# A change to a kernel

A Trainium2 kernel in raw Bass. Each change is traced through the code before it is run; then its result is given, and at the end why.

## The inputs

From the reference program:

~~~python
kernel_name = 'mk_sandwich_d4_jaxref_r8_0198a7'
~~~

The reference program's inputs, by name, type and shape:

~~~text
L0_attn_x: float32 [8, 256, 128]
L0_attn_w_q: float32 [128, 1024]
L0_attn_w_k: float32 [128, 1024]
L0_attn_w_v: float32 [128, 2048]
L0_attn_w_a: float32 [128, 16]
L0_attn_w_b: float32 [128, 16]
L0_attn_w_g: float32 [128, 2048]
L0_attn_w_out: float32 [2048, 128]
L0_attn_A_log: float32 [16]
L0_attn_dt_bias: float32 [16]
L0_attn_conv_q: float32 [1024, 4]
L0_attn_conv_k: float32 [1024, 4]
L0_attn_conv_v: float32 [2048, 4]
L0_attn_norm_w: float32 [128]
L0_ffn_wqkv: float32 [2, 128, 1536]
L0_ffn_q_scale: float32 [2, 64]
L0_ffn_k_scale: float32 [2, 64]
L0_ffn_wo: float32 [2, 512, 128]
L0_ffn_ln_g: float32 [2, 128]
L0_ffn_ln_b: float32 [2, 128]
L0_ffn_w1: float32 [2, 128, 682]
L0_ffn_b1: float32 [2, 682]
L0_ffn_w2: float32 [2, 341, 128]
L0_ffn_b2: float32 [2, 128]
L1_attn_W1_q: float32 [64, 256]
L1_attn_W2_q: float32 [64, 256]
L1_attn_W1_k: float32 [64, 128]
L1_attn_W2_k: float32 [64, 128]
L1_attn_Wv: float32 [128, 128]
L1_attn_bv: float32 [128]
L1_attn_Wo: float32 [128, 128]
L1_attn_bo: float32 [128]
L1_ffn_w1_w: float32 [512, 128]
L1_ffn_w1_s: float32 [512]
L1_ffn_w2_w: float32 [512, 128]
L1_ffn_w2_s: float32 [512]
L1_ffn_h1_w: float32 [512, 512]
L1_ffn_h1_s: float32 [512]
L1_ffn_h2_w: float32 [512, 512]
L1_ffn_h2_s: float32 [512]
L1_ffn_w3_w: float32 [128, 512]
L1_ffn_w3_s: float32 [128]
L2_attn_Wq: float32 [128, 1024]
L2_attn_Wk: float32 [128, 1024]
L2_attn_Wv: float32 [128, 1024]
L2_attn_Wo: float32 [1024, 128]
L2_ffn_gate_W: float32 [128, 8]
L2_ffn_gate_b: float32 [8]
L2_ffn_expert_W: float32 [8, 128, 128]
L2_ffn_expert_b: float32 [8, 128]
L3_attn_ln1_w: float32 [128]
L3_attn_ln1_b: float32 [128]
L3_attn_ln2_w: float32 [128]
L3_attn_ln2_b: float32 [128]
L3_attn_m1_W_in: float32 [512, 128]
L3_attn_m1_conv_w: float32 [256, 4]
L3_attn_m1_conv_b: float32 [256]
L3_attn_m1_W_xp: float32 [136, 256]
L3_attn_m1_W_dt: float32 [256, 8]
L3_attn_m1_dt_b: float32 [256]
L3_attn_m1_A_log: float32 [256, 64]
L3_attn_m1_D: float32 [256]
L3_attn_m1_W_out: float32 [128, 256]
L3_attn_m2_W_in: float32 [512, 128]
L3_attn_m2_conv_w: float32 [256, 4]
L3_attn_m2_conv_b: float32 [256]
L3_attn_m2_W_xp: float32 [136, 256]
L3_attn_m2_W_dt: float32 [256, 8]
L3_attn_m2_dt_b: float32 [256]
L3_attn_m2_A_log: float32 [256, 64]
L3_attn_m2_D: float32 [256]
L3_attn_m2_W_out: float32 [128, 256]
L3_ffn_w_gate: int32 [384, 128]
L3_ffn_w_up: int32 [384, 128]
L3_ffn_w_down: int32 [128, 384]
~~~

## The kernel

This version passes the check below. Parts that the changes do not touch are left out, as marked.

~~~python
from contextlib import ExitStack
import concourse.bass as bass
from concourse import mybir
F32 = mybir.dt.float32
BF16 = mybir.dt.bfloat16
I32 = mybir.dt.int32
ALU = mybir.AluOpType
ACT = mybir.ActivationFunctionType
AXX = mybir.AxisListType.X
P = 128
B, T, D = 8, 256, 128
NT = B * T // P
TPB = T // P
# ... lines 14 to 17 left out
        self.nc, self.dram, self.parts, self.cleared = nc, dram, 0, []
        sb = lambda name, shape, dt=F32: ctx.enter_context(nc.sbuf_tensor(name, shape, dt))
        self.banks = ctx.enter_context(nc.psum_tensor("banks", [P, 8, 512], F32))
        self.bank = [self.banks[:, i, :] for i in range(8)]
        self.X = sb("residual", [P, NT, D])
        self.Y = sb("block_out", [P, NT, D])
        self.HT = sb("norm_featmajor", [P, B, PAD + T])
        self.H = sb("norm", [P, NT, D])
        self.ident = sb("ident", [P, P])
class Part:
# ... lines 28 to 33 left out
    def sb(self, name, shape, dt=F32):
        return self.ctx.enter_context(self.nc.sbuf_tensor(f"{name}_{self.id}", shape, dt))
    def sem(self, name):
        self.sems.append(self.nc.alloc_semaphore(f"{name}_{self.id}"))
        return self.sems[-1]
# ... lines 39 to 50 left out
def load_residual(k):
    nc = k.nc
    with Part(k) as p:
        loaded = p.sem("loaded")
        with nc.Block() as block:
            @block.sync
            def _(sp):
                sp.dma_start(k.X[:], k.dram["x"]).then_inc(loaded, 16)
                sp.dma_start(k.ident[:], k.dram["ident"]).then_inc(loaded, 16)
# ... lines 60 to 63 left out
def store_residual(k):
    nc = k.nc
    with Part(k) as p:
        stored = p.sem("stored")
# ... lines 68 to 72 left out
def layer_norm_steps(nc, dve, src, stats, mv, rstd, var_ready, rstd_ready, r, apply):
    HALF = NT // 2
# ... lines 75 to 88 left out
def normalise(k, add_y=False, make_ht=True, src=None, affine=None, norm=True, meanwhile=None):
# ... lines 90 to 92 left out
    with Part(k) as p:
# ... lines 94 to 97 left out
        H = k.H
        var_ready, rstd_ready = p.sem("var"), p.sem("rstd")
        tile_ready, h_ready, turned = p.sem("tile"), p.sem("h"), p.sem("turned")
# ... lines 101 to 156 left out
def ffn_ternary(k, add_y):
# ... lines 158 to 160 left out
    with Part(k) as p:
# ... lines 162 to 168 left out
        loaded, w3_loaded = p.sem("loaded"), p.sem("w3_loaded")
        pair, gated, prod = p.sem("pair"), p.sem("gated"), p.sem("prod")
        lin = [p.sem("lin1"), p.sem("lin2")]
        gelu = [p.sem("gelu1"), p.sem("gelu2")]
        down, out = p.sem("down"), p.sem("out")
        def weights(sp):
# ... lines 175 to 178 left out
            sp.dma_start(s3[:], k.dram["l1f_s3"].partition_broadcast(P)).then_inc(w3_loaded, 16)
        normalise(k, add_y, meanwhile=weights)
        with nc.Block() as block:
# ... lines 182 to 207 left out
            def _(act):
                act.wait_ge(loaded, 48)
                with act.Fori(0, NCH) as c:
                    for ob in range(KB):
                        act.wait_ge(pair, c * KB + ob + 1)
                        nc.scalar.activation(gate[:, ob, :], k.bank[ob][:], ACT.Silu,
                                             scale=sc[:, 0, ob:ob + 1]).then_inc(gated, 1)
                    for l in range(2):
                        for ob in range(KB):
                            act.wait_ge(lin[l], c * KB + ob + 1)
                            nc.scalar.activation(hid[l + 1][:, ob, :], k.bank[4 * l + ob][:], ACT.Gelu,
                                                 scale=sc[:, 2 + l, ob:ob + 1]).then_inc(gelu[l], 1)
            @block.vector
            def _(dve):
                dve.sem_inc(out, 1)
# ... lines 223 to 234 left out
def ffn_int8(k, add_y):
# ... lines 236 to 239 left out
    with Part(k) as p:
# ... lines 241 to 244 left out
        loaded, scaled = p.sem("loaded"), p.sem("scaled")
        pair, gated, prod, down, out = p.sem("pair"), p.sem("gated"), p.sem("prod"), p.sem("down"), p.sem("out")
# ... lines 247 to 250 left out
        with nc.Block() as block:
# ... lines 252 to 277 left out
            def _(dve):
                dve.sem_inc(out, 1)
# ... lines 280 to 289 left out
def lay_out_experts(i, d, np):
    E = 8
# ... lines 292 to 297 left out
def ffn_experts(k, add_y):
# ... lines 299 to 301 left out
    with Part(k) as p:
# ... lines 303 to 305 left out
        S, M, W, V = (p.sb(n, [P, NT, E]) for n in ("score", "mask", "weight", "tmp"))
# ... lines 307 to 309 left out
        AT = p.sb("weighted_act", [P, 2, E, D])
# ... lines 311 to 315 left out
        loaded, gates, clipped, exped = p.sem("loaded"), p.sem("gates"), p.sem("clipped"), p.sem("exped")
        weighed, w_turned, wt_ready = p.sem("weighed"), p.sem("w_turned"), p.sem("wt_ready")
        experts, staged, biases, biased = p.sem("experts"), p.sem("staged"), p.sem("biases"), p.sem("biased")
        taken_dve, taken_act, summed, added = p.sem("taken_dve"), p.sem("taken_act"), p.sem("summed"), p.sem("added")
# ... lines 320 to 324 left out
        def weights(sp):
            sp.dma_start(gw[:], k.dram["l2f_gw"]).then_inc(loaded, 16)
            sp.dma_start(gb[:], k.dram["l2f_gb"].partition_broadcast(P)).then_inc(loaded, 16)
            sp.dma_start(ew[:], k.dram["l2f_ew"]).then_inc(loaded, 16)
            sp.dma_start(iota[:], k.dram["iota8"].partition_broadcast(P)).then_inc(loaded, 16)
            sp.dma_start(eb[:], k.dram["l2f_eb"]).then_inc(loaded, 16)
        normalise(k, add_y, meanwhile=weights)
        with nc.Block() as block:
            @block.tensor
            def _(pe):
# ... lines 335 to 353 left out
                nc.tensor.transpose(turned, W[:].rearrange("p t e -> p (t e)"), k.ident[:]).then_inc(w_turned, 1)
# ... lines 355 to 363 left out
            def _(act):
                def weigh(t):
# ... lines 366 to 370 left out
                    for e in range(E):
                        src = ZS[:, t, e] if t < STAGED else by_expert(pair(t))[:, e]
                        i = nc.scalar.activation(AT[:, n % 2, e], src, ACT.Identity, scale=W[:, t, e:e + 1])
                    i.then_inc(taken_act, 1)
                def bias(n):
                    act.wait_ge(biases, n + 1)
                    nc.scalar.activation(BS[:, FOUR * n:FOUR * (n + 1), :], bias_bank(n).rearrange("p (t d) -> p t d", d=D),
                                         ACT.Copy).then_inc(biased, 1)
                act.wait_ge(experts, 1)
                nc.scalar.activation(ZS[:, 0], by_expert(pair(0)), ACT.Copy).then_inc(staged, 1)
                act.wait_ge(clipped, 1)
                nc.scalar.activation(W[:], S[:], ACT.Exp).then_inc(exped, 1)
                for t in range(1, STAGED):
                    act.wait_ge(experts, t + 1)
                    nc.scalar.activation(ZS[:, t], by_expert(pair(t)), ACT.Copy).then_inc(staged, 1)
                act.wait_ge(w_turned, 1)
                nc.scalar.activation(WT[:], turned, ACT.Copy).then_inc(wt_ready, 1)
# ... lines 388 to 397 left out
            def _(pool):
                v = nc.gpsimd
                def add_bias(t):
                    pool.wait_ge(biased, t // FOUR + 1)
                    pool.wait_ge(summed, t // 2 + 1)
                    v.tensor_tensor(k.Y[:, t], k.Y[:, t], BS[:, t], ALU.add)
                def add_up(t):
# ... lines 405 to 413 left out
                    v.tensor_tensor(k.Y[:, t], ES[:], BS[:, t], ALU.add)
# ... lines 415 to 418 left out
            def _(dve):
# ... lines 420 to 428 left out
                v.tensor_tensor(S[:], S[:], over(r[:], E), ALU.subtract).then_inc(clipped, 1)
# ... lines 430 to 473 left out
                def add_up(t):
                    n = t // 2
                    v.tensor_reduce(k.Y[:, t], DT[:, n % 3].rearrange("p e d -> p d e"), AXX, ALU.add).then_inc(summed, 1)
# ... lines 477 to 483 left out
def lay_out_flash(i, d, np):
    for n in "qkv":
        d[f"l2a_w{n}"] = i[f"L2_attn_W{n}"]
    d["l2a_wo"] = by_blocks(i["L2_attn_Wo"])
    d["l2a_forget"] = np.tile(np.array([-3e38, 0, 0, 0], np.float32), 4)
    d["l2a_keep"] = np.tile(np.array([0, 1, 1, 1], np.float32), 4)
def flash_attn(k, add_y):
    nc, H, DK, NJ = k.nc, 16, 64, 4
    C = H * DK
    CB = C // P
    HG = 4
    units = [(g, t) for g in range(H // HG) for t in range(TPB)]
    NU = len(units)
# ... lines 497 to 539 stand in the diff
                    if n > 0 or not isinstance(b, int) or b > 0:
                        pe.wait_ge(projected, b * 12 + n)
                    o = k.bank[7]
                    if n < 8:
                        for h in range(2):
                            c = n % 4 * 2 + h
                            i = nc.tensor.matmul(o[:, h * T:(h + 1) * T], w["qk"[n // 4]][:, c * P:(c + 1) * P], xb[:],
                                                 start=True, stop=True)
                    else:
                        t, h = (n - 8) // 2, (n - 8) % 2
                        i = nc.tensor.matmul(o, xb[:, t * P:(t + 1) * P], w["v"][:, h * 512:(h + 1) * 512],
                                             start=True, stop=True)
                    i.then_inc(proj, 1)
                def score(b, slot, u):
                    g, t = units[u]
                    s = u % 2
                    if u == 0:
                        pe.wait_ge(projected, b * 12 + 8)
                    pe.wait_ge(shifted, b * NU + u + 1)
                    for h in range(HG):
                        c, r = (g * HG + h) // 2, (g * HG + h) % 2 * DK
                        i = nc.tensor.matmul(k.bank[2 * s + h % 2][:, h // 2 * T:(h // 2 + 1) * T],
                                             qk2[r:r + DK, slot, 0, c, t * P:(t + 1) * P], qk2[r:r + DK, slot, 1, c, :],
                                             start=True, stop=True)
                    i.then_inc(scores, 1)
                def turn(b, u):
                    s = u % 2
                    pe.wait_ge(weighted, b * NU + u + 3)
                    pe.wait_ge(pt_ready, b * NU + u + 1)
                    for h in range(HG):
                        for kt in range(TPB):
                            n = h * TPB + kt
                            i = nc.tensor.transpose(k.bank[4 + n // 4][:, n % 4 * P:(n % 4 + 1) * P],
                                                    SW[:, s, h, kt * P:(kt + 1) * P], k.ident[:])
                    i.then_inc(turned, 1)
                def values(b, slot, u):
                    g, t = units[u]
                    s = u % 2
# ... lines 578 to 593 stand in the diff
                            project(behind, 1 - slot, FILLS[u][0])
                        if u + 2 < NU:
                            score(b, slot, u + 2)
                        elif more:
                            score(behind, 1 - slot, u + 2 - NU)
                        if more and len(FILLS[u]) > 1:
                            project(behind, 1 - slot, FILLS[u][1])
# ... lines 601 to 629 stand in the diff
                act.sem_inc(heads_out, 1)
                def read_out(b, slot, n):
                    act.wait_ge(proj, b * 12 + n + 1)
                    nc.scalar.activation(dest(slot, n), k.bank[7], ACT.Copy).then_inc(projected, 1)
                def evacuate(b, u):
                    s = u % 2
                    act.wait_ge(turned, b * NU + u + 3)
                    for h in range(2):
                        i = nc.scalar.activation(PT[:, s, 4 * h:4 * h + 4, :],
                                                 k.bank[4 + h][:].rearrange("p (a q) -> p a q", q=P), ACT.Copy)
                    i.then_inc(pt_ready, 1)
# ... lines 641 to 674 stand in the diff
                with pool.Fori(0, B) as b:
                    for u in range(NU):
                        s = u % 2
                        pool.wait_ge(w_ready, b * NU + u + 1)
                        pool.wait_ge(turned, b * NU + u + 1)
                        nc.gpsimd.tensor_tensor(SW[:, s].rearrange("p h (j t) -> p (h j) t", j=NJ),
                                                S[:, s].rearrange("p h (j t) -> p (h j) t", j=NJ),
                                                over(f[:, s, :], T // NJ), ALU.mult).then_inc(weighted, 1)
            @block.vector
            def _(dve):
# ... lines 685 to 692 stand in the diff
                    for h in range(2):
                        vv.tensor_reduce(bm[:, s, 8 * h:8 * h + 8], k.bank[2 * s + h][:].rearrange("p (a t) -> p a t", a=8),
                                         AXX, ALU.max)
# ... lines 696 to 706 stand in the diff
                                             k.bank[2 * s + h][:].rearrange("p (a t) -> p a t", a=8),
                                             over(m[:, s, 8 * h:8 * h + 8], T // NJ), ALU.subtract)
                    i.then_inc(shifted, 1)
                def weigh(b, u):
# ... lines 711 to 732 stand in the diff
                    for u in range(NU):
                        if u + 1 < NU:
                            shift(b, u + 1)
# ... lines 736 to 741 stand in the diff
def lay_out_plucker(i, d, np):
    wq = [i["L1_attn_W1_q"].T, i["L1_attn_W2_q"].T]
    d["l1a_wx"] = np.concatenate([wq[0][:D], wq[1][:D], i["L1_attn_W1_k"].T, i["L1_attn_W2_k"].T,
                                  i["L1_attn_Wv"].T], 1)
    d["l1a_wprev"] = np.concatenate([wq[0][D:], wq[1][D:]], 1)
    d["l1a_wo"] = i["L1_attn_Wo"].T
    d["l1a_bias"] = np.stack([i["L1_attn_bv"], i["L1_attn_bo"]])
    d["causal"] = np.triu(np.ones((P, P), np.float32))
def plucker_attn(k, add_y):
    nc, H, LC = k.nc, 16, 6
# ... lines 752 to 755 left out
    with Part(k) as p:
        wx, wprev, wo = p.sb("wx", [P, 4 * 64 + D]), p.sb("wprev", [P, 2 * 64]), p.sb("wo", [P, D])
# ... lines 758 to 761 left out
        HALF, STEP = H // 2, P + DH
        v = p.sb("v_spread", [P, TPB * H * P + P // 2])
        v_of = lambda kt, h: v[:, (kt * H + h) * P:(kt * H + h + 1) * P]
        diagonal = lambda kt, a: v[:, (kt * H + a * HALF) * P:(kt * H + a * HALF) * P + HALF * STEP].rearrange(
# ... lines 766 to 770 left out
        E = p.sb("probs", [P, 2, 4, T + P])
        rsum = p.sb("rsum", [P // 2, 2, T])
        OT = p.sb("heads_out_featmajor", [P, T])
        loaded, xb_ready, proj = p.sem("loaded"), p.sem("xb_ready"), p.sem("proj")
        sq_ready, norm_ready, lines_ready = p.sem("sq_ready"), p.sem("norm_ready"), p.sem("lines_ready")
        turned, t_act, t_dve = p.sem("turned"), p.sem("t_act"), p.sem("t_dve")
        scores, exped, masked, heads = p.sem("scores"), p.sem("exped"), p.sem("masked"), p.sem("heads")
        ot_ready, final, done = (p.sem(n) for n in ("ot_ready", "final", "done"))
        zeroed, v_ready = p.sem("zeroed"), p.sem("v_ready")
        out_bank = lambda a: k.bank[6 + a][:, 0:T]
        def weights(sp):
            sp.dma_start(wx[:], k.dram["l1a_wx"]).then_inc(loaded, 16)
            sp.dma_start(wprev[:], k.dram["l1a_wprev"]).then_inc(loaded, 16)
            sp.dma_start(wo[:], k.dram["l1a_wo"]).then_inc(loaded, 16)
            sp.dma_start(bias[:], k.dram["l1a_bias"].partition_broadcast(P)).then_inc(loaded, 16)
            sp.dma_start(causal[:], k.dram["causal"]).then_inc(loaded, 16)
        normalise(k, add_y, meanwhile=weights)
        with nc.Block() as block:
            @block.tensor
            def _(pe):
                pe.wait_ge(loaded, 80)
                def out_of(pe, b, g):
                    s, a = g % 2, g // 2
                    pe.wait_ge(masked, b * G + g + 1)
                    if g == 0 and not (isinstance(b, int) and b == 0):
                        pe.wait_ge(ot_ready, 2 * b)
                    if g == 2 and not (isinstance(b, int) and b == 0):
                        pe.wait_ge(done, b)
# ... lines 799 to 811 left out
                def turn_lines(b):
                    pe.wait_ge(lines_ready, b + 1)
                    for n in range(4):
                        for g in range(G):
                            i = nc.tensor.transpose(k.bank[n][:, g * P:(g + 1) * P],
                                                    qk[:, n // 2, n % 2, 4 * g:4 * g + 4, :].rearrange("p h c -> p (h c)"),
                                                    k.ident[:])
                        i.then_inc(turned, 1)
                def score(b, g):
# ... lines 821 to 825 left out
                    for kt in range(TPB):
                        for r in range(4):
                            rows = slice(SLOT * r, SLOT * (r + 1))
                            i = nc.tensor.matmul(k.bank[r][:, kt * T:kt * T + (T - kt * P)],
                                                 qkT[rows, 1, g, kt * P:(kt + 1) * P], qkT[rows, 0, g, kt * P:T],
                                                 start=True, stop=True)
                    i.then_inc(scores, 1)
                def last_projection(b):
                    pe.wait_ge(ot_ready, 2 * b + 2)
                    for t in range(TPB):
                        i = nc.tensor.matmul(k.bank[7][:, 256 + t * D:256 + (t + 1) * D], OT[:, t * P:(t + 1) * P], wo[:],
                                             start=True, stop=True)
                    i.then_inc(final, 1)
                def batch(b, behind, before):
                    turn_lines(b)
                    if behind is not None:
                        pe.wait_ge(v_ready, b + 1)
                        project(pe, behind)
                    if before is not None:
                        last_projection(before)
                    score(b, 0)
                    for g in range(1, G):
                        score(b, g)
                        out_of(pe, b, g - 1)
                    out_of(pe, b, G - 1)
                project(pe, 0)
                batch(0, 1, None)
                with pe.Fori(1, B - 1) as b:
                    batch(b, b + 1, b - 1)
                batch(B - 1, None, B - 2)
                last_projection(B - 1)
            @block.scalar
            def _(act):
                with act.Fori(0, B) as b:
                    for n in (0, 2):
                        act.wait_ge(turned, b * 4 + n + 1)
                        nc.scalar.activation(qkT[:, n // 2, :, 0:P], k.bank[n].rearrange("p (g t) -> p g t", g=G),
                                             ACT.Copy).then_inc(t_act, 1)
                    for g in range(G):
# ... lines 865 to 868 left out
                        nc.scalar.activation(E[:, s], k.banks[:, 0:4, 0:T + P], ACT.Exp, scale=LC ** -0.5).then_inc(exped, 1)
# ... lines 870 to 885 left out
            def _(dve):
# ... lines 887 to 889 left out
                def load_x(b):
                    vv.tensor_copy(xb[:], k.HT[:, bass.ds(b, 1), PAD - 1:PAD + T].rearrange("p a t -> p (a t)")).then_inc(xb_ready, 1)
# ... lines 892 to 932 left out
                def mask(b, g):
                    dve.wait_ge(exped, b * G + g + 1)
                    for c in (0, T):
                        at = E[:, g % 2, :, c:c + P]
                        i = vv.tensor_tensor(at, at, across(causal[:], 4), ALU.mult)
                    i.then_inc(masked, 1)
                def divide(b, a):
# ... lines 940 to 942 left out
                    vv.tensor_tensor(OT[a * P // 2:(a + 1) * P // 2, :], out_bank(a)[0:P // 2, :], rsum[:, a],
                                     ALU.mult).then_inc(ot_ready, 1)
                def add_bias(b):
                    dve.wait_ge(final, b + 1)
                    vv.tensor_tensor(k.Y[:, bass.ds(b * TPB, TPB), :], k.bank[7][:, 256:512].rearrange("p (t d) -> p t d", d=D),
                                     across(bias[:, 1, :], TPB), ALU.add).then_inc(done, 1)
                def batch(b, behind, before):
                    if behind is not None:
                        load_x(behind)
                    spread(b)
                    for n in (1, 3):
                        dve.wait_ge(turned, b * 4 + n + 1)
                        vv.tensor_copy(qkT[:, n // 2, :, P:T], k.bank[n].rearrange("p (g t) -> p g t", g=G)).then_inc(t_dve, 1)
                    if before is not None:
                        divide(before, 1)
                    if behind is not None:
                        points(behind)
                    mask(b, 0)
                    if behind is not None:
                        norms(behind)
                    if before is not None:
                        add_bias(before)
                    mask(b, 1)
                    mask(b, 2)
                    mask(b, 3)
                    divide(b, 0)
                    if behind is not None:
                        lines(behind)
# ... lines 971 to 1018 left out
def shift_tokens(k, shifted, affine, l):
    nc, HALF = k.nc, D // 2
    with Part(k) as p:
        mats = p.sb("shift", [P, 2, P])
        loaded, moved = p.sem("loaded"), p.sem("moved")
        with nc.Block() as block:
            @block.sync
            def _(sp):
                sp.dma_start(mats[:], k.dram["l0f_shift"]).then_inc(loaded, 16)
                sp.dma_start(affine[:], k.dram[f"l0f_ln{l}"].partition_broadcast(P)).then_inc(loaded, 16)
# ... lines 1029 to 1044 left out
def window_attention_layer(k, l, add_y):
    nc, H, DK, HALF = k.nc, 8, 64, 32
    CB, HG, NU, W0, W1 = H * DK // P, 4, 2, P, 192
    with Part(k) as p:
        wqkv, wo = p.sb("wqkv", [P, 3 * 512]), p.sb("wo", [P, CB, D])
# ... lines 1050 to 1058 left out
        S = p.sb("scores", [P, 2, HG, W0 + W1])
        E = p.sb("probs", [P, 2, HG, W0 + T])
# ... lines 1061 to 1063 left out
        O = p.sb("heads_out", [P, TPB, 512])
        OT = p.sb("heads_out_featmajor", [P, CB, T])
# ... lines 1066 to 1069 left out
        q = {n: p.sem(n) for n in names}
        hout = k.bank[7].rearrange("p (t h d) -> p t h d", t=TPB, h=HG)
        def weights(sp):
            sp.dma_start(wqkv[:], k.dram[f"l0f_wqkv{l}"]).then_inc(q["loaded"], 16)
            sp.dma_start(wo[:], k.dram[f"l0f_wo{l}"]).then_inc(q["loaded"], 16)
            sp.dma_start(qks[:], k.dram[f"l0f_qks{l}"].partition_broadcast(P)).then_inc(q["loaded"], 16)
# ... lines 1076 to 1085 left out
        with nc.Block() as block:
            @block.tensor
            def _(pe):
                pe.wait_ge(q["loaded"], 80)
                def score(b, u):
                    for h in range(HG):
                        hd = HG * u + h
# ... lines 1093 to 1103 left out
                def heads_of(b, u):
                    pe.wait_ge(q["pt_act"], (b * NU + u) * 2 + 2)
                    pe.wait_ge(q["pt_dve"], b * NU + u + 1)
                    pe.wait_ge(q["heads_out"], b * NU + u + 1)
# ... lines 1108 to 1122 left out
                def batch(b, behind):
                    pe.wait_ge(q["rotated"], b + 1)
                    pe.wait_ge(q["y_added"], b + 1)
                    for n in range(4):
                        for c in range(CB):
                            i = nc.tensor.transpose(k.bank[n][:, c * P:(c + 1) * P],
                                                    qk[:, n % 2, n // 2].rearrange("p h d -> p (h d)")[:, c * P:(c + 1) * P],
                                                    k.ident[:])
                        i.then_inc(q["turned"], 1)
                    if behind is not None:
                        project(behind, 0)
                    pe.wait_ge(q["t_act"], b * 2 + 2)
                    pe.wait_ge(q["t_dve"], b * 2 + 2)
                    score(b, 0)
                    if behind is not None:
                        project(behind, 1)
                        pe.wait_ge(q["read_out"], behind * TPB + 2)
                    pe.wait_ge(q["s_read"], b * NU + 1)
                    score(b, 1)
                    turn(b, 0)
                    pe.wait_ge(q["s_read"], b * NU + NU)
                    turn(b, 1)
                    pe.wait_ge(q["v_moved"], b + 1)
                    heads_of(b, 0)
                    heads_of(b, 1)
                    pe.wait_ge(q["heads_out"], b * NU + NU + 1)
                    for n in range(CB * TPB):
                        c, t = n // TPB, n % TPB
                        i = nc.tensor.transpose(k.bank[n // 4][:, n % 4 * P:(n % 4 + 1) * P], O[:, t, c * P:(c + 1) * P],
                                                k.ident[:])
                    i.then_inc(q["o_turned"], 1)
                    pe.wait_ge(q["ot_ready"], b + 1)
                    for t in range(TPB):
                        for c in range(CB):
                            i = nc.tensor.matmul(k.bank[2][:, t * D:(t + 1) * D], OT[:, c, t * P:(t + 1) * P], wo[:, c, :],
                                                 start=c == 0, stop=c == CB - 1)
                    i.then_inc(q["final"], 1)
# ... lines 1160 to 1165 left out
            def _(act):
                def read_out(b, t):
                    act.wait_ge(q["proj"], b * TPB + t + 1)
                    nc.scalar.activation(raw[:, t], k.banks[:, 4:7, :], ACT.Copy).then_inc(q["read_out"], 1)
                def batch(b, behind):
                    if not isinstance(b, int) or b > 0:
                        act.wait_ge(q["heads"], b * NU)
                    act.wait_ge(q["read_out"], b * TPB + TPB)
                    nc.scalar.activation(v[:], raw[:, :, 2, :], ACT.Copy).then_inc(q["v_moved"], 1)
                    for n in (0, 2):
                        act.wait_ge(q["turned"], b * 4 + n + 1)
                        nc.scalar.activation(qkT[:, n // 2, :, 0:P], k.bank[n].rearrange("p (c t) -> p c t", c=CB),
                                             ACT.Copy).then_inc(q["t_act"], 1)
                    if behind is not None:
                        act.wait_ge(q["v_moved"], b + 1)
                        act.wait_ge(q["rotated"], b + 1)
                        for t in range(TPB):
                            read_out(behind, t)
                    for u in range(NU):
                        act.wait_ge(q["maxed"], b * NU + u + 1)
                        for h in range(HG):
                            for t in range(TPB):
                                src = S[:, u, h, 0:W0] if t == 0 else S[:, u, h, W0:]
                                dst = E[:, u, h, 0:W0] if t == 0 else E[:, u, h, W0 + T - W1:]
                                i = nc.scalar.activation(dst, src, ACT.Exp, scale=8.0, bias=mx[:, u, h, t:t + 1],
                                                         accum_out=rs[:, u, h, t:t + 1])
                        i.then_inc(q["exped"], 1)
                    for u in range(NU):
                        for n in (0, 1):
                            act.wait_ge(q["p_turned"], (b * NU + u) * 3 + n + 1)
                            nc.scalar.activation(ET[:, u, 4 * n:4 * n + 4, :], k.bank[TB[u] + n].rearrange("p (a t) -> p a t", t=P),
                                                 ACT.Copy).then_inc(q["pt_act"], 1)
                    act.wait_ge(q["o_turned"], b + 1)
                    for n in range(2):
                        i = nc.scalar.activation(OT[:, 2 * n:2 * n + 2, :], k.bank[n].rearrange("p (c t) -> p c t", t=T), ACT.Copy)
                    i.then_inc(q["ot_ready"], 1)
# ... lines 1202 to 1229 left out
            def _(dve):
                vv = nc.vector
                dve.sem_inc(q["heads_out"], 1)
                dve.sem_inc(q["y_added"], 1)
# ... lines 1234 to 1280 left out
                def out(b, u):
                    dve.wait_ge(q["heads"], b * NU + u + 1)
                    vv.reciprocal(rs[:, u], rs[:, u])
                    dve.drain()
                    for t in range(TPB):
                        i = vv.tensor_tensor(O[:, t, u * 256:(u + 1) * 256].rearrange("p (h d) -> p h d", d=DK),
                                             hout[:, t], over(rs[:, u, :, t], DK), ALU.mult)
                    i.then_inc(q["heads_out"], 1)
                def batch(b, behind):
                    if behind is not None:
                        load_x(behind)
                    for n in (1, 3):
                        dve.wait_ge(q["turned"], b * 4 + n + 1)
                        vv.tensor_copy(qkT[:, n // 2, :, P:T], k.bank[n].rearrange("p (c t) -> p c t", c=CB)).then_inc(q["t_dve"], 1)
                    for u in range(NU):
                        banded(b, u)
                        if behind is not None:
                            norms(behind, u)
                    for u in range(NU):
                        copy_turned(b, u)
                    out(b, 0)
                    if behind is not None:
                        normalised(behind)
                    out(b, 1)
                    if behind is not None:
                        rotated(behind)
                    dve.wait_ge(q["final"], b + 1)
                    y = k.Y[:, bass.ds(b * TPB, TPB), :]
                    vv.tensor_tensor(y, k.bank[2][:, 0:TPB * D].rearrange("p (t d) -> p t d", d=D), y, ALU.add).then_inc(q["y_added"], 1)
                    dve.drain()
# ... lines 1311 to 1318 left out
def window_ffn_layer(k, l):
    nc, KB, CH = k.nc, 3, 512
    NCH, bpc = B * T // CH, CH // T
    with Part(k) as p:
# ... lines 1323 to 1326 left out
        loaded, pair, gated, prod, down, out = (p.sem(n) for n in ("loaded", "pair", "gated", "prod", "down", "out"))
# ... lines 1328 to 1391 left out
def gated_delta(k, add_y):
    normalise(k, add_y)
    nc, H, DK, DV, HG = k.nc, 16, 64, 128, 4
    NG = H // HG
# ... lines 1396 to 1398 left out
    LAG, DEPTH, RING, BK, BLOCKS = 2, 4, 4, 16, 8
    with Part(k) as p:
        wq, wk, wv = p.sb("wq", [P, KD]), p.sb("wk", [P, KD]), p.sb("wv", [P, VD])
        wg, wout = p.sb("wg", [P, VD]), p.sb("wout", [P, H, D])
        tri, hide, ident = p.sb("tri", [P, 2, P]), p.sb("hide", [P, P], BF16), p.sb("ident_bf16", [P, P], BF16)
# ... lines 1404 to 1409 left out
        AT, PT = p.sb("A_turned", [P, RING, TPB, HG, P]), p.sb("QK_turned", [P, RING, TPB, HG, P])
# ... lines 1411 to 1415 left out
        snb, sp, rq2 = (p.sb(n, [P, RING, TPB, HG]) for n in ("minus_beta_k", "beta_k", "q_power"))
# ... lines 1417 to 1420 left out
        wd, S = p.sb("weighted", [P, HG, DV]), p.sb("state", [P, 2, DV])
# ... lines 1422 to 1434 left out
        def quads(eng, step, start):
            at = lambda b, hg: (b * NG + hg, b, hg)
# ... lines 1437 to 1450 left out
        with nc.Block() as block:
# ... lines 1452 to 1474 left out
            def _(pe):
                mm, tr = nc.tensor.matmul, nc.tensor.transpose
                hd = lambda bank, h: k.bank[bank][:, h * P:(h + 1) * P]
# ... lines 1478 to 1630 left out
                def out(a, e, c):
                    qe, b, hg = e
                    wait(pe, "yT", 2 * qe + c + 1)
                    if c == 0:
                        wait(pe, "gate", 2 * qe + 2)
                        if a is not None:
                            wait(pe, "vtok", 2 * a[0] + 2)
                    else:
                        wait(pe, "done", 2 * qe + 1)
                        if a is not None:
                            wait(pe, "conv", 4 * a[0] + 2)
                    for h in range(HG):
                        i = mm(k.bank[5][:, 0:D], yT[:, c, h, :], wout[:, hg * HG + h, :], start=h == 0, stop=h == HG - 1)
                    i.then_inc(q["fin"], 1)
# ... lines 1645 to 1706 left out
            def _(act):
# ... lines 1708 to 1746 left out
                def copy_v(a, c):
# ... lines 1748 to 1751 left out
                    for h in range(HG):
                        i = fn(v[:, hg, c, h, :], k.bank[4 + c][:, h * P:(h + 1) * P], ACT.Identity,
                               scale=rn[:, hg, c, HG + h:HG + h + 1])
# ... lines 1755 to 1996 left out
                    vv.tensor_scalar(sp[:, hg], snb[:, hg], -1.0, None, ALU.mult).then_inc(q["sp"], 1)
# ... lines 1998 to 2089 left out
def delta_prologue(k, p, m):
    nc, H, TH = k.nc, 16, NT * 16
    wab, al = p.sb("wab", [P, 2 * H]), p.sb("alog_dtbias", [P, 2, H])
# ... lines 2093 to 2163 left out
                v.tensor_copy(m["ident"][:], k.ident[:])
# ... lines 2165 to 2167 left out
def lay_out_mamba(i, d, np):
    E, N, R = 2 * D, 64, D // 16
# ... lines 2170 to 2189 left out
        loaded = own.sem("loaded")
# ... lines 2191 to 2230 left out
SN, SE = 64, 2
# ... lines 2232 to 2394 left out
def mamba_scan(k, m, mem):
# ... lines 2396 to 2398 left out
    with Part(k) as p:
# ... lines 2400 to 2409 left out
        CBANK, BBANK, ABANK, LEAD, AHEAD = 2, 3, 4, 4, 2
# ... lines 2411 to 2425 left out
        with nc.Block() as block:
# ... lines 2427 to 2533 left out
            def _(dve):
                v = nc.vector
                v.memset(k.banks[:, ABANK:ABANK + 2 * SE, :], 0.0).then_inc(q["da_zeroed"], 1)
                def scan(c, n, s):
# ... lines 2538 to 2543 left out
                    at = ABANK + s % 2 * SE
# ... lines 2545 to 2602 left out
def build_program(nc, dram, todo=None):
# ... lines 2604 to 2638 left out
    dram = {n: nc.dram_tensor(f"in_{n}", a.shape, mybir.dt.from_np(a.dtype), kind="ExternalInput").ap()
            for n, a in arrays.items()}
# ... lines 2641 to 2644 left out
~~~

## The check

Each version is built for the chip and then run in the instruction-level simulator with its race detector on. The run must end, and the outputs must be finite and agree with the reference within bounds. A version can fail by a data race, a semaphore race, a deadlock, NaN or inf, wrong values, a read of memory that it has not written, or a refusal by the build. The simulator fills memory that was never written with NaN and refuses most reads of bytes that still belong to an earlier tile. The race detector takes semaphore waits and drains, with what follows from them, as order. Queue order serves between TensorE's matmuls and transposes, except in the row-tile case below; on another engine it does not order a compute instruction's write after an earlier compute instruction's read, whatever the distance. It also counts as data races, when nothing orders them, two engines on one PSUM bank and 32-partition quadrant, reads included; two matmuls from different row tiles of one tiling mode into one bank and quadrant; and two Pool instructions in which different Q7 cores both read or both write the same 16 partitions, the cores being counted from each operand's start partition. A wait on an engine's compute instruction covers its earlier compute instructions. Most reads of SBUF or PSUM bytes last written under another tensor's name are refused, padding included.

## Change 1, to the kernel above

~~~diff
--- before.py
+++ after.py
@@ -497,43 +497,45 @@
     with Part(k) as p:
         w = {n: p.sb("w" + n, [P, C]) for n in "qkv"}
         wo = p.sb("wo", [P, CB, D])
-        forget, keep = p.sb("forget", [P, 16]), p.sb("keep", [P, 16])
+        forget = p.sb("forget", [P, 16])
         xb = p.sb("x_batch", [P, T])
         qk2 = p.sb("qk_featmajor", [P, 2, 2, CB, T])
         v2 = p.sb("v", [P, 2, TPB, C])
         S = p.sb("probs", [P, 2, HG, T])
         SW = p.sb("weighted", [P, 2, HG, T])
         PT = p.sb("weighted_keymajor", [P, 2, HG * TPB, P])
-        O = p.sb("heads_out", [P, TPB, C])
         OT = p.sb("heads_out_featmajor", [P, CB, T])
         bm, m, al, ls, rs, f = (p.sb(n, [P, 2, 16]) for n in ("bm", "m", "alpha", "l", "rowsum", "f"))
+        later = lambda x, s: x[:, s, :].rearrange("p (h j) -> p h j", j=NJ)[:, :, 1:]
+        sooner = lambda x, s: x[:, s, :].rearrange("p (h j) -> p h j", j=NJ)[:, :, 0:NJ - 1]
         loaded, xb_ready = p.sem("loaded"), p.sem("xb_ready")
         proj, projected = p.sem("proj"), p.sem("projected")
         scores, shifted, exped = p.sem("scores"), p.sem("shifted"), p.sem("exped")
         w_ready, weighted, turned, pt_ready = p.sem("w_ready"), p.sem("weighted"), p.sem("turned"), p.sem("pt_ready")
         heads, heads_out = p.sem("heads"), p.sem("heads_out")
-        o_turned, ot_ready, final, done = p.sem("o_turned"), p.sem("ot_ready"), p.sem("final"), p.sem("done")
+        final = p.sem("final")
         qk_flat = [qk2[:, n].rearrange("p a c t -> p (a c t)") for n in range(2)]
         v_flat = [v2[:, n].rearrange("p a c -> p (a c)") for n in range(2)]
         dest = lambda slot, n: (qk_flat if n < 8 else v_flat)[slot][:, n % 8 * 512:(n % 8 + 1) * 512]
         FILLS = ((0, 1), (2, 3), (4, 5), (6, 7), (8,), (9,), (10,), (11,))
         def batches(eng, batch):
-            with eng.Fori(0, B // 2 - 1) as i:
-                batch(2 * i, 0, 2 * i + 1)
-                batch(2 * i + 1, 1, 2 * i + 2)
-            batch(B - 2, 0, B - 1)
-            batch(B - 1, 1, None)
+            batch(0, 0, 1, None)
+            batch(1, 1, 2, 0)
+            with eng.Fori(1, B // 2 - 1) as i:
+                batch(2 * i, 0, 2 * i + 1, 2 * i - 1)
+                batch(2 * i + 1, 1, 2 * i + 2, 2 * i)
+            batch(B - 2, 0, B - 1, B - 3)
+            batch(B - 1, 1, None, B - 2)
         def weights(sp):
             for n in "qkv":
                 sp.dma_start(w[n][:], k.dram[f"l2a_w{n}"]).then_inc(loaded, 16)
             sp.dma_start(forget[:], k.dram["l2a_forget"].partition_broadcast(P)).then_inc(loaded, 16)
-            sp.dma_start(keep[:], k.dram["l2a_keep"].partition_broadcast(P)).then_inc(loaded, 16)
             sp.dma_start(wo[:], k.dram["l2a_wo"]).then_inc(loaded, 16)
         normalise(k, add_y, meanwhile=weights)
         with nc.Block() as block:
             @block.tensor
             def _(pe):
-                pe.wait_ge(loaded, 96)
+                pe.wait_ge(loaded, 80)
                 def project(b, slot, n):
                     if n == 0:
                         pe.wait_ge(xb_ready, b + 1)
@@ -578,16 +580,23 @@
                     pe.wait_ge(pt_ready, b * NU + u + 2)
                     pe.wait_ge(heads_out, b * NU + u + 1)
                     if u == 0:
-                        pe.wait_ge(done, b + 1)
                         pe.wait_ge(projected, b * 12 + 12)
                     for h in range(HG):
                         hd = g * HG + h
                         at = h % 2 * 2 + h // 2
                         for kt in range(TPB):
-                            i = nc.tensor.matmul(k.bank[6][:, h * DK:(h + 1) * DK], PT[:, s, at * TPB + kt, :],
-                                                 v2[:, slot, kt, hd * DK:(hd + 1) * DK], start=kt == 0, stop=kt == TPB - 1)
+                            i = nc.tensor.matmul(k.bank[6][h % 2 * DK:(h % 2 + 1) * DK, h // 2 * P:(h // 2 + 1) * P],
+                                                 v2[:, slot, kt, hd * DK:(hd + 1) * DK], PT[:, s, at * TPB + kt, :],
+                                                 start=kt == 0, stop=kt == TPB - 1)
                     i.then_inc(heads, 1)
-                def batch(b, slot, behind):
+                def last_projection(b):
+                    pe.wait_ge(heads_out, b * NU + NU + 1)
+                    for t in range(TPB):
+                        for c in range(CB):
+                            i = nc.tensor.matmul(k.bank[6][:, 256 + t * D:256 + (t + 1) * D], OT[:, c, t * P:(t + 1) * P],
+                                                 wo[:, c, :], start=c == 0, stop=c == CB - 1)
+                    i.then_inc(final, 1)
+                def batch(b, slot, behind, before):
                     more = behind is not None
                     for u in range(NU):
                         if more:
@@ -601,29 +610,17 @@
                         turn(b, u)
                         if u > 0:
                             values(b, slot, u - 1)
-                    values(b, slot, NU - 1)
-                    pe.wait_ge(pt_ready, b * NU + NU + 1)
-                    pe.wait_ge(heads_out, b * NU + NU + 1)
-                    if more:
-                        pe.wait_ge(projected, behind * 12 + 12)
-                    for c in range(CB):
-                        for t in range(TPB):
-                            n = c * TPB + t
-                            i = nc.tensor.transpose(k.bank[4 + n // 4][:, n % 4 * P:(n % 4 + 1) * P],
-                                                    O[:, t, c * P:(c + 1) * P], k.ident[:])
-                            if n % 4 == 3:
-                                i.then_inc(o_turned, 1)
-                    pe.wait_ge(ot_ready, b * 4 + 4)
-                    for t in range(TPB):
-                        for c in range(CB):
-                            i = nc.tensor.matmul(k.bank[6][:, t * D:(t + 1) * D], OT[:, c, t * P:(t + 1) * P],
-                                                 wo[:, c, :], start=c == 0, stop=c == CB - 1)
-                    i.then_inc(final, 1)
+                        elif before is not None:
+                            values(before, 1 - slot, NU - 1)
+                        if u == 1 and before is not None:
+                            last_projection(before)
                 for n in range(12):
                     project(0, 0, n)
                 score(0, 0, 0)
                 score(0, 0, 1)
                 batches(pe, batch)
+                values(B - 1, 1, NU - 1)
+                last_projection(B - 1)
             @block.scalar
             def _(act):
                 act.sem_inc(pt_ready, 1)
@@ -641,34 +638,38 @@
                 def out(b, u):
                     g, t = units[u]
                     act.wait_ge(heads, b * NU + u + 1)
-                    nc.scalar.activation(O[:, t, g * HG * DK:(g + 1) * HG * DK], k.bank[6][:, 0:HG * DK],
-                                         ACT.Copy).then_inc(heads_out, 1)
-                def batch(b, slot, behind):
+                    nc.scalar.activation(OT[:, 2 * g:2 * g + 2, t * P:(t + 1) * P],
+                                         k.bank[6][:, 0:2 * P].rearrange("p (c t) -> p c t", t=P), ACT.Copy).then_inc(heads_out, 1)
+                def out_block(b):
+                    act.wait_ge(final, b + 1)
+                    nc.scalar.activation(k.Y[:, bass.ds(b * TPB, TPB), :],
+                                         k.bank[6][:, 256:].rearrange("p (t d) -> p t d", d=D), ACT.Copy)
+                def batch(b, slot, behind, before):
                     for u in range(NU):
                         s = u % 2
                         act.wait_ge(shifted, b * NU + u + 3)
-                        nc.scalar.activation(al[:, s, :], al[:, s, :], ACT.Exp, scale=DK ** -0.5)
+                        nc.scalar.activation(later(al, s), later(al, s), ACT.Exp, scale=DK ** -0.5)
                         nc.scalar.activation(S[:, s], S[:, s], ACT.Exp, scale=DK ** -0.5).then_inc(exped, 1)
                         if u > 0:
                             evacuate(b, u - 1)
+                        elif before is not None:
+                            evacuate(before, NU - 1)
                         if behind is not None:
                             for n in FILLS[u]:
                                 read_out(behind, 1 - slot, n)
+                        if u == 2 and before is not None:
+                            out_block(before)
                         if u > 1:
                             out(b, u - 2)
-                    evacuate(b, NU - 1)
-                    out(b, NU - 2)
-                    out(b, NU - 1)
-                    for n in range(4):
-                        act.wait_ge(o_turned, b * 4 + n + 1)
-                        nc.scalar.activation(OT[:, 2 * n:2 * n + 2, :], k.bank[4 + n][:].rearrange("p (c t) -> p c t", t=T),
-                                             ACT.Copy).then_inc(ot_ready, 1)
-                    act.wait_ge(final, b + 1)
-                    nc.scalar.activation(k.Y[:, bass.ds(b * TPB, TPB), :],
-                                         k.bank[6][:, 0:TPB * D].rearrange("p (t d) -> p t d", d=D), ACT.Copy).then_inc(done, 1)
+                        elif before is not None:
+                            out(before, NU - 2 + u)
                 for n in range(12):
                     read_out(0, 0, n)
                 batches(act, batch)
+                evacuate(B - 1, NU - 1)
+                out(B - 1, NU - 2)
+                out(B - 1, NU - 1)
+                out_block(B - 1)
             @block.gpsimd
             def _(pool):
                 pool.sem_inc(weighted, 2)
@@ -685,8 +686,7 @@
                 vv = nc.vector
                 dve.sem_inc(shifted, 2)
                 dve.sem_inc(turned, 2)
-                dve.sem_inc(done, 1)
-                dve.wait_ge(loaded, 96)
+                dve.wait_ge(loaded, 80)
                 def shift(b, u):
                     s = u % 2
                     dve.wait_ge(scores, b * NU + u + 1)
@@ -696,11 +696,7 @@
                     dve.drain()
                     vv.tensor_tensor_scan(m[:, s, :], forget[:], bm[:, s, :], 0.0, ALU.add, ALU.max)
                     dve.drain()
-                    vv.tensor_tensor(al[:, s, 1:16], m[:, s, 0:15], m[:, s, 1:16], ALU.subtract)
-                    dve.drain()
-                    vv.memset(al[:, s, 0:1], 0.0)
-                    dve.drain()
-                    vv.tensor_tensor(al[:, s, :], al[:, s, :], keep[:], ALU.mult)
+                    vv.tensor_tensor(later(al, s), sooner(m, s), later(m, s), ALU.subtract)
                     dve.wait_ge(weighted, b * NU + u + 1)
                     for h in range(2):
                         i = vv.tensor_tensor(S[:, s, 2 * h:2 * h + 2, :].rearrange("p h (j t) -> p (h j) t", j=NJ),
@@ -711,22 +707,20 @@
                     s = u % 2
                     dve.wait_ge(exped, b * NU + u + 1)
                     vv.tensor_reduce(rs[:, s, :], S[:, s].rearrange("p h (j t) -> p (h j) t", j=NJ), AXX, ALU.add)
-                    vv.tensor_tensor(al[:, s, :], al[:, s, :], keep[:], ALU.mult)
                     dve.drain()
                     vv.tensor_tensor_scan(ls[:, s, :], al[:, s, :], rs[:, s, :], 0.0, ALU.mult, ALU.add)
                     dve.drain()
                     vv.reciprocal(f[:, s, :], ls[:, s, :])
                     dve.drain()
                     f4 = f[:, s, :].rearrange("p (h j) -> p h j", j=NJ)
-                    a4 = al[:, s, :].rearrange("p (h j) -> p h j", j=NJ)
-                    vv.tensor_tensor(f4[:, :, 0:3], f4[:, :, 0:3], a4[:, :, 1:4], ALU.mult)
+                    vv.tensor_tensor(f4[:, :, 0:3], f4[:, :, 0:3], later(al, s), ALU.mult)
                     for j in (2, 1, 0):
                         dve.drain()
                         i = vv.tensor_tensor(f4[:, :, j], f4[:, :, j], f4[:, :, j + 1], ALU.mult)
                     i.then_inc(w_ready, 1)
                 def load_x(b):
                     vv.tensor_copy(xb[:], k.HT[:, bass.ds(b, 1), PAD:PAD + T].rearrange("p a t -> p (a t)")).then_inc(xb_ready, 1)
-                def batch(b, slot, behind):
+                def batch(b, slot, behind, before):
                     if behind is not None:
                         dve.wait_ge(proj, b * 12 + 12)
                         load_x(behind)
@@ -736,6 +730,8 @@
                         elif behind is not None:
                             shift(behind, 0)
                         weigh(b, u)
+                vv.memset(al[:], 0.0)
+                dve.drain()
                 load_x(0)
                 shift(0, 0)
                 batches(dve, batch)
~~~

### Trace

Step 1. The hunks in order.
- Setup: `keep` and `O` go; `later` and `sooner` are views [P,4,3] of a [P,16] slot; `o_turned`, `ot_ready`, `done` go. `batches` peels batches 0 and 1 and passes `before`. One DMA fewer; PE waits for 80.
- `values`: output becomes bank 6, 64 partitions by 128 columns per head; the `done` wait goes. `last_projection` is new, in bank 6 columns 256:512.
- PE batch: the tail goes; `values(before, 1 - slot, NU - 1)` at u=0, `last_projection(before)` at u=1, a final pair after the loop.
- ACT: `out` writes OT; `out_block` writes k.Y; the tails of `before` move to u=0, 1, 2.
- DVE: `keep` multiplies, the one-column memset and two drains go; one `vv.memset(al[:], 0.0)` with a drain is added.

Step 2. Load counts. Three weights, `forget` and `wo` give 5*16 = 80, equal to both waits. No printed line of the part reads `keep` any more.

Step 3. Batch arguments with B=8. Peeled: 0 (before None), 1 (before 0). `Fori(1, 3)` gives 2, 3, 4, 5 with before 1, 2, 3, 4. Then 6 (before 5) and 7 (before 6). Slots alternate 0,1, so `before` is in slot 1-slot each time, and the last `values(B - 1, 1, NU - 1)` uses slot 1.

Step 4. Is the swapped matmul the same mathematics? lhsT is v2 [128 keys, 64], rhs is PT [128 keys, 128 queries], so the output is [64 features, 128 queries]. Head 4g+h lies in feature block c = 2g+h//2 at partitions (h%2)*64. Output and `OT[:, 2 * g:2 * g + 2, t * P:(t + 1) * P]` agree with that, and `wo[:, c, :]` uses the same blocks.
The output starts at partition 0 or 64 with M=64, and K is 128 from partition 0, so there is only one row tile.

Step 5. Do the start flags destroy a sum in bank 6? The Trainium skill's page on PSUM says first_mm clears bits, not data, over the bank and the written quadrants. Each head runs kt=0 then kt=1 back to back, and head 2's start comes after head 0 has finished. In `last_projection`, c runs inside t, so t=0 is complete before t=1 clears its bits. No group is open across another's start.

Step 6. Bank 6 between PE and ACT, around batch b. `heads_out` starts at 1.
- PE u=0: `values(before, 7)` waits for heads_out 8b, i.e. out(before,6), which ACT issues at its u=0.
- PE u=1: `values(b, 0)` waits for 8b+1, i.e. out(before,7). `last_projection(before)` waits for before*8+9 = 8b+1, the same value.
- Could ACT read columns 0:256 for out(b,0) while PE writes 256:512? That would be a bank conflict. At ACT u=2, `out_block(before)` comes before `out(b, 0)`, and its `act.wait_ge(final, b + 1)` takes the projection's last increment. Closed.
- Could PE write values(b,1) while `out_block` still reads? It waits for heads_out 8b+2, which is out(b,0), later on ACT than `out_block`; the wait covers earlier ACT instructions. This also replaces the `done` wait.

Step 7. OT reuse. out(b,0) overwrites OT only after the final wait in `out_block(before)`. out(before,6) and out(before,7) come before the projection that reads them. For batch 0 nothing is earlier. In the epilogue ACT runs evacuate, out 6, out 7, out_block; PE's values(7,7) wants pt_ready 65 and heads_out 64, then the projection wants 65. All are supplied.

Step 8. PT and banks 4 and 5. turn(b,0) waits for pt_ready 8b+1: base 1 plus 8b evacuations, the last being evacuate(before,7) at ACT u=0. That one waits for turned 8*before+10 = 8b+2, the base of 2 plus turn(before,7). evacuate(b,1) overwrites PT slot 1, read by values(before,7); turn(b,1) follows those matmuls on PE and its completion is awaited. evacuate(b,0) overwrites slot 0, and values(before,6) precedes turn(b,0).

Step 9. v2 slot 1-slot is read by values(before,7) at u=0 while `read_out(behind, 1 - slot, n)` fills that slot. FILLS gives n=0 to 7 (the qk part) for u=0 to 3; n=8 is first at u=4. Its `proj` wait is for a projection behind values(before,7) on PE. No overlap in time. For qk, all scores of `before` precede project(behind,0).
The removed `projected` wait protected bank 7 from the O transposes, which are gone; `project` keeps its own wait.

Step 10. Deadlock? PE u=0: project(behind,0); score(b,2) needs shift(b,0), done by DVE at u=7 of before; the second project needs read_out 0, which ACT reaches after exps and evacuate(before,7), both supplied earlier. turn(b,0) needs Pool, from DVE, from ACT's exp at the start. values(before,7) then needs out(before,6), whose heads are ready. PE u=1: values(b,0) needs out(before,7), which follows evacuate(b,0) and read_outs 2, 3, all behind work PE has already issued. ACT u=2: `final` comes from PE u=1, ahead of project(behind,4). No cycle.

Step 11. `al`. Column j=0 must be zero for the scan to reset per head. The one memset covers [P,2,16]; afterwards only `later` is written, by DVE and by ACT's Exp, so j=0 stays 0, as the `keep` product left it. `dve.drain()` separates the memset from the first `later` write, and ACT's first read waits for shifted 3, incremented after it.
Is `later(al, s)` in shift(u+2) ordered after weigh(u)'s reads? The f4 product reads it, then the j loop drains. ACT's Exp of u is ordered by `exped`, waited for in weigh(u).

Step 12. Removed drains. The m scan is drained before the subtraction and before the S operations that read m. The subtraction and the S operations share no written bytes. The `shifted` increment on a later S operation covers the subtraction. In weigh, the drain before the scan still covers rs. The f4 operands are all [P,4,3].

Step 13. k.Y: `ds` over (2i-1)*2 starts at 2 for i=1, within 16 tiles. Bank 6 [256:512] as [P,2,128] matches. SBUF shrinks by O.

Step 14. Nothing stays open. The riskiest new access is `last_projection(before)` writing bank 6 after values(b,0), while ACT has still to read both halves. It is closed by the `final` wait in `out_block` placed before `out(b, 0)`, and by the heads_out wait in values(b,1). What remains is a builder rule on the register expressions. The forecast is that the version passes.

Verdict before the run: it passes the check (chance of passing: 90 in 100).

### Result

The version passed the check. It also gave the right result on a Trainium2 chip.

## Why change 1 passed

A near version failed with a data race:

~~~text
PsumBankConflict: PSUM bank conflict (core 0): Activation READ(banks) and the earlier PE WRITE(banks) both use PSUM bank 6, partitions 0-31, and nothing orders them: the earlier instruction is PE instruction #8432 and engine Activation is only synchronized with PE instructions through #8426.
Prior Instruction I-11166 :  PE Matmult out=[dt.float32@banks_set+3200:[[4096, 64], [1, 128]]] in=[dt.float32@weighted_keymajor_19_set+384:[[2048, 128], [1, 128]], dt.float32@v_19_set+3200:[[4096, 128], [1, 64]]] start_tensor_calc=False stop_tensor_calc=True tile_size=(128, 64) tile_position=(0, 0) 
[cut]
~~~

From that version to this one:

~~~diff
--- before.py
+++ after.py
@@ -609,10 +609,10 @@
                             project(behind, 1 - slot, FILLS[u][1])
                         turn(b, u)
-                        if u == 1 and before is not None:
-                            last_projection(before)
                         if u > 0:
                             values(b, slot, u - 1)
                         elif before is not None:
                             values(before, 1 - slot, NU - 1)
+                        if u == 1 and before is not None:
+                            last_projection(before)
                 for n in range(12):
                     project(0, 0, n)
~~~

The tightest place is bank 6 in the second trip (u=1), where `values(b, slot, u - 1)` now comes before `last_projection(before)`. In batch 7, where `behind` is None, the latest PE work that ACT has waited for when `out_block(before)` reads bank 6 is the one behind `act.wait_ge(final, b + 1)`. In earlier batches the `proj` waits of read_outs 4 and 5, which stand ahead of `out_block` at u=2, already cover values(b,0). The check states that a wait on an engine's compute instruction covers its earlier compute instructions, so in this order `final` also covers values(b,0). The next bank 6 write, values(b,1), waits for heads_out 8b+2, which is out(b,0), and that follows `out_block` on ACT.

In the near version the projection came first, so `final` left values(b,0) uncovered. The printed write fits: `banks_set+3200` is bank 6 plus 128 columns, and the operands at +384 and +3200 give s=0, slot 1, kt=1, head 2. That is values(b,0) of an odd batch, and by the waits above only batch 7 leaves it uncovered. PE #8432 is the sixth matmul after #8426, as head 2, kt=1 would be if #8426 ends the projection. The Activation read is likely `out_block(before)`, since the message does not print it. The columns differ, but the rule goes by bank and 32-partition quadrant. The message and the PSUM page agree on that.

The trace in hindsight. The forecast was right. Step 6 decided it, with `final` ahead of `out(b, 0)` and the heads_out wait 8b+2. It tested out(b,0) against the projection but never asked whether `out_block` could read while values(b,0) writes. Step 14 names the order "after values(b,0)" without saying that `final` therefore covers it.

One small slip is in step 12: "The f4 operands are all [P,4,3]". That holds for the product with `later(al, s)`, while the three operations of the j loop take `f4[:, :, j]`, which is [P,4].

The counts 80, 8b+1, 8b+2, 64 and 65 recount correctly. The result settles step 14's doubt about register expressions such as `2 * i - 1`.

To carry over. When two kinds of results share one PSUM bank in different columns, check for each reader that the waits its engine has passed by then cover every matmul into that bank and quadrant that does not itself wait for that read, not only those into the columns it reads, especially where two calls on the tensor queue could be swapped.
